# A change to a kernel

A Trainium2 kernel in raw Bass. Each change is traced through the code before it is run; then its result is given, and at the end why.

## The inputs

From the reference program:

~~~python
kernel_name = 'mk_gnn_ffn_d4_gnn_r32_1fc59a'
~~~

The reference program's inputs, by name, type and shape:

~~~text
x: float32 [625, 768]
src: int32 [10000]
dst: int32 [10000]
L0_gnn_W1s: float32 [768, 768]
L0_gnn_b1s: float32 [768]
L0_gnn_W1d: float32 [768, 768]
L0_gnn_b1d: float32 [768]
L0_gnn_attn1: float32 [8, 96]
L0_gnn_ln1_w: float32 [768]
L0_gnn_ln1_b: float32 [768]
L0_gnn_Wos: float32 [768, 768]
L0_gnn_bos: float32 [768]
L0_gnn_Wod: float32 [768, 768]
L0_gnn_bod: float32 [768]
L0_gnn_attno: float32 [1, 768]
L0_gnn_lno_w: float32 [768]
L0_gnn_lno_b: float32 [768]
L0_ffn_w1: float32 [64, 768, 16]
L0_ffn_w2: float32 [768, 64, 16]
L1_gnn_W1: float32 [768, 2048]
L1_gnn_a1_src: float32 [4, 512]
L1_gnn_a1_dst: float32 [4, 512]
L1_gnn_b1: float32 [2048]
L1_gnn_W2: float32 [2048, 768]
L1_gnn_a2_src: float32 [1, 768]
L1_gnn_a2_dst: float32 [1, 768]
L1_gnn_b2: float32 [768]
L1_ffn_w_router: float32 [8, 768]
L1_ffn_expert_bias: float32 [8]
L1_ffn_Wg: float32 [8, 1536, 768]
L1_ffn_Wu: float32 [8, 1536, 768]
L1_ffn_Wd: float32 [8, 768, 1536]
L1_ffn_sg: float32 [1536, 768]
L1_ffn_su: float32 [1536, 768]
L1_ffn_sd: float32 [768, 1536]
L2_gnn_W1: float32 [768, 768]
L2_gnn_b1: float32 [768]
L2_gnn_W2: float32 [768, 768]
L2_gnn_b2: float32 [768]
L2_ffn_weight: float32 [768, 768]
L3_gnn_W: float32 [64, 64]
L3_gnn_attn_l: float32 [1, 12, 64]
L3_gnn_attn_r: float32 [1, 12, 64]
L3_gnn_W_res: float32 [64, 64]
L3_ffn_Wg: float32 [768, 8]
L3_ffn_W1: float32 [8, 768, 96]
L3_ffn_b1: float32 [8, 96]
L3_ffn_W2: float32 [8, 96, 768]
L3_ffn_b2: float32 [8, 768]
~~~

## The kernel

This version passes the check below. Parts that the changes do not touch are left out, as marked.

~~~python
from contextlib import ExitStack
import concourse.bass as bass
from concourse import mybir
ALU = mybir.AluOpType
ACT = mybir.ActivationFunctionType
AX = mybir.AxisListType.X
F32 = mybir.dt.float32
BF16 = mybir.dt.bfloat16
I32 = mybir.dt.int32
N = 625
P = 125
T = N // P
D = 768
C = D // 128
HALF = D // 2
E = 10000
ET = E // P
RING = 3
SLAB = C * D
NEG = -1.0e30
EPS = 1e-5
SLOPE = 0.2
NCP = 16
KH = 64
# ... lines 25 to 31 stand in the diff
        self.sem, self.n = sem, 0
    def mark(self, ins):
        ins.then_inc(self.sem, 1)
        self.n += 1
        return self.n
    def mark_dma(self, ins):
        ins.then_inc(self.sem, 16)
        self.n += 16
        return self.n
def wait(eng, count, value):
    if value > 0:
        eng.wait_ge(count.sem, value)
def step(eng, count, ins):
    eng.wait_ge(count.sem, count.mark(ins))
class Kit:
    def __init__(self, nc, ctx, a):
        self.nc, self.a = nc, a
        def sb(name, shape, dt=F32):
            return ctx.enter_context(nc.sbuf_tensor(name, shape, dt))
        def count(name):
            return Count(ctx.enter_context(nc.semaphore(name)))
        self.x = sb("x", [P, T, D])
        self.xn = sb("xn", [P, T, D])
        self.xT = sb("xT", [128, C, N])
        self.ring = sb("ring", [128, RING, SLAB])
# ... lines 57 to 62 left out
        self.ident = sb("ident", [128, 128])
        self.ones = sb("ones", [128, 128])
        self.kcol = sb("kcol", [128, NCP])
# ... lines 66 to 72 stand in the diff
        self.emptied = count("psum_emptied")
        self.var_ready = count("var_ready")
        self.std_ready = count("std_ready")
        self.dve_step = count("dve_step")
        self.act_step = count("act_step")
        self.pool_step = count("pool_step")
        self.pe_step = count("pe_step")
        self.act_ready = count("act_ready")
        self.dve_ready = count("dve_ready")
        self.dve_for_pe = count("dve_for_pe")
        self.act_for_pe = count("act_for_pe")
        self.params_in = count("params_in")
        self.stored = count("stored")
        self.slab_in = [count(f"slab_in{i}") for i in range(RING)]
        self.slab_free = count("slab_free")
        self.gathered = [count(f"gathered{i}") for i in range(4)]
# ... lines 89 to 94 stand in the diff
        self.dense = {8: nc.dram_tensor("dense_logits8", (N * N, 8), F32, kind="Internal").ap(),
                      1: nc.dram_tensor("dense_logits1", (N * N, 1), F32, kind="Internal").ap()}
    def reset(self, keep=0):
        self.at = keep
    def carve(self, parts, *shape):
# ... lines 100 to 104 left out
        assert self.at <= self.arena_words, self.at
        if len(shape) == 2:
            v = v.rearrange("p (a b) -> p a b", a=shape[0])
# ... lines 108 to 119 stand in the diff
            self.issued += 1
        self.used_before += uses
    def slab(self, eng, n=0):
        i = self.used + n
        eng.wait_ge(self.slab_in[i % RING].sem, 16 * (i // RING + 1))
        return self.ring[:, i % RING, :]
# ... lines 126 to 128 left out
def plan_slabs(k):
    a = k.a
    def add(ap, parts=128):
        k.slabs.append((ap, parts, ap.shape[1]))
# ... lines 133 to 136 left out
    for h in range(2):
        add(a["L0_ffn_w2"][:, h * 4 * D:(h + 1) * 4 * D])
    for h in range(H_L1):
# ... lines 140 to 149 stand in the diff
        add(a["L3_ffn_W2"][:, h * 4 * D:(h + 1) * 4 * D], F3)
    k.used_before = 0
def halves(ap):
    return ap.rearrange("p (b f) -> p b f", b=2)[:, :, 0:HALF]
# ... lines 154 to 157 left out
def graph_stage(k):
    nc, a = k.nc, k.a
    k.reset()
    iota = k.carve(P, N)
    fill = k.carve(P, 5000)
# ... lines 163 to 168 left out
    ready0, pe0, st0, pool0 = k.dve_for_pe.n, k.pe_step.n, k.stored.n, k.pool_step.n
    dve0 = k.dve_ready.n
    counts_in = []
    with nc.Block() as block:
        @block.sync
        def _(sp):
# ... lines 175 to 178 left out
            sp.wait_ge(k.dve_ready.sem, dve0 + 1)
# ... lines 180 to 183 left out
            sp.wait_ge(k.params_in.sem, k.params_in.n)
            sp.wait_ge(k.stored.sem, k.stored.n)
        @block.gpsimd
        def _(pool):
            step(pool, k.pool_step, pool.iota(iota[:, :], [[1, N]], base=0, channel_multiplier=0,
                                       allow_small_or_imprecise_dtypes=True))
            step(pool, k.pool_step, pool.memset(k.ident[:, :], 0.0))
            step(pool, k.pool_step, pool.affine_select(out=k.ident[:, :], in_=k.ident[:, :], compare_op=ALU.not_equal,
                                                fill=1.0, base=0, pattern=[[-1, 128]], channel_multiplier=1))
            step(pool, k.pool_step, pool.memset(k.ones[:, :], 1.0))
            step(pool, k.pool_step, pool.iota(k.kcol[:, :], [[-1, NCP]], base=-2, channel_multiplier=0,
                                       allow_small_or_imprecise_dtypes=True))
            step(pool, k.pool_step, pool.iota(k.kcol2[0:64, :], [[-2, NCP // 2]], base=-2, channel_multiplier=0,
                                       allow_small_or_imprecise_dtypes=True))
            step(pool, k.pool_step, pool.iota(k.kcol2[64:128, :], [[-2, NCP // 2]], base=-3, channel_multiplier=0,
                                       allow_small_or_imprecise_dtypes=True))
# ... lines 200 to 261 left out
    f0, e0, d0, v0, rs0 = k.filled.n, k.emptied.n, k.dve_for_pe.n, k.var_ready.n, k.std_ready.n
    with nc.Block() as block:
        @block.sync
        def _(sp):
            k.feed(sp, 0)
# ... lines 267 to 287 left out
        def _(act):
            if normalise:
                for t in range(T):
                    deviation(k, act, st[:, t, :], v0 + t + 1)
            for c in range(C):
                act.wait_ge(k.filled.sem, f0 + c + 1)
                k.emptied.mark(act.activation(k.xT[:, c, :].rearrange("p (t n) -> p t n", t=T), tiles(k.ps[:, c % 4, :]), ACT.Copy))
def node_major(pe, out, lhs, w, chunks, cols=D, start=True, stop=True):
    for c in chunks:
        for b in range(2):
            last = pe.matmul(out[0:P, b * 512:b * 512 + cols // 2], lhs(c), w(c)[:, b * cols // 2:(b + 1) * cols // 2],
                             start=start and c == chunks[0], stop=stop and c == chunks[-1])
    return last
def feature_major(pe, out, parts, lhs, rhs, chunks):
    for c in chunks:
        for lo, hi in ((0, 512), (512, N)):
            last = pe.matmul(out[0:parts, lo:hi], lhs(c), rhs(c)[:, lo:hi], start=c == chunks[0], stop=c == chunks[-1])
    return last
# ... lines 306 to 310 left out
    f0, e0, p0 = k.filled.n, k.emptied.n, k.params_in.n
# ... lines 312 to 366 left out
    p0, s0, a0, l0, sc0 = k.params_in.n, k.dve_ready.n, k.act_ready.n, k.logits_ready.n, k.scattered.n
# ... lines 368 to 370 left out
        def _(sp):
            k.params_in.mark_dma(sp.dma_start(attn_b, a[attn][0:P, :]))
            k.feed(sp, 0)
# ... lines 374 to 398 left out
def gat2_dense_stage(k, heads, faug, ln_w, ln_b, last_layer):
# ... lines 400 to 410 left out
    p0 = k.params_in.n
    in0 = [s.n for s in k.dense_in]
    neg0, exp0, tr0, wt0, agg0, e0, el0 = (k.dve_ready.n, k.act_for_pe.n, k.filled.n, k.dve_for_pe.n,
                                           k.pe_step.n, k.emptied.n, k.act_ready.n)
    v0, rs0 = k.var_ready.n, k.std_ready.n
    with nc.Block() as block:
# ... lines 417 to 492 left out
        def _(pe):
            def aggregate(n):
                j, h = n // heads, n % heads
                pe.wait_ge(k.dve_for_pe.sem, wt0 + n + 1)
                if h == 0 and j >= 2:
                    pe.wait_ge(k.emptied.sem, e0 + j - 1)
# ... lines 499 to 508 left out
            for n in range(T * heads):
                j, h = n // heads, n % heads
                pe.wait_ge(k.act_for_pe.sem, exp0 + n + 1)
                if n >= 2:
                    pe.wait_ge(k.dve_for_pe.sem, wt0 + n - 1)
# ... lines 514 to 523 left out
    for heads, bs, bd, attn, w, b, last in ((8, "L0_gnn_b1s", "L0_gnn_b1d", "L0_gnn_attn1", "L0_gnn_ln1_w", "L0_gnn_ln1_b", False),
                                            (1, "L0_gnn_bos", "L0_gnn_bod", "L0_gnn_attno", "L0_gnn_lno_w", "L0_gnn_lno_b", True)):
# ... lines 526 to 536 left out
def spline_stage(k):
    nc, a = k.nc, k.a
    k.reset()
    G = KG * N
# ... lines 541 to 546 stand in the diff
    with nc.Block() as block:
# ... lines 548 to 553 stand in the diff
            for n in range(NG):
                A, B = bufs[:, n % 2, 0, :], bufs[:, n % 2, 1, :]
                dve.wait_ge(k.act_ready.sem, b0 + 2 * n + 1)
                if n >= 2:
                    dve.wait_ge(k.pe_step.sem, e0 + n - 1)
# ... lines 559 to 565 stand in the diff
            act.wait_ge(k.dve_ready.sem, s0 + 1)
            for n, (c, g) in enumerate(groups):
                A, B = bufs[:, n % 2, 0, :], bufs[:, n % 2, 1, :]
                if n >= 2:
                    act.wait_ge(k.dve_for_pe.sem, ba0 + n - 1)
                for i in range(KG):
                    kk = g * KG + i
                    k.act_step.mark(act.activation(A[:, i * N:(i + 1) * N], u[:, c, :], ACT.Abs, bias=k.kcol[:, kk:kk + 1]))
# ... lines 574 to 580 stand in the diff
                if n >= 1:
                    act.wait_ge(k.dve_for_pe.sem, ba0 + n)
# ... lines 583 to 588 stand in the diff
                pool.wait_ge(k.dve_ready.sem, s0 + 2 + n)
                k.pool_step.mark(pool.tensor_tensor(A, A, sq[:, 0, :], ALU.mult))
        @block.tensor
        def _(pe):
            for n, (c, g) in enumerate(groups):
                if n % 12 == 0:
                    w = k.slab(pe).rearrange("p (g k o) -> p g k o", k=KG, o=KH)
                pe.wait_ge(k.dve_for_pe.sem, ba0 + n + 1)
# ... lines 597 to 602 left out
                if n % 12 == 11:
                    pe.wait_ge(k.pe_step.sem, k.pe_step.n)
                    pe.sem_inc(k.slab_free.sem, 1)
# ... lines 606 to 613 left out
    f0, e0, ba0, a0 = k.filled.n, k.emptied.n, k.dve_for_pe.n, k.act_ready.n
    dr0 = k.dve_ready.n
    with nc.Block() as block:
        @block.sync
        def _(sp):
            k.feed(sp, 2)
        @block.scalar
        def _(act):
            act.wait_ge(k.dve_ready.sem, dr0 + 2)
            for i in range(8):
                k.act_step.mark(act.activation(A[:, i, :], u2, ACT.Abs, bias=k.kcol2[:, i:i + 1]))
            act.wait_ge(k.act_step.sem, k.act_step.n)
            k.act_ready.mark(act.activation(A, A, ACT.Relu, bias=k.two[:, :], scale=-1.0))
            act.wait_ge(k.act_ready.sem, k.act_ready.n)
            k.act_ready.mark(act.activation(S, A, ACT.Square))
        @block.vector
        def _(dve):
# ... lines 631 to 640 left out
            for t in range(T):
                dve.wait_ge(k.filled.sem, f0 + t + 1)
                xt = k.x[:, t, :].rearrange("p (b f) -> p b f", b=2)
# ... lines 644 to 660 left out
    ident = k.ident[0:P, 0:P].rearrange("p (o c) -> p o c", o=1).broadcast_to([P, T, P])
    d0, f0, a0, r0 = k.dve_for_pe.n, k.filled.n, k.act_ready.n, k.dve_ready.n
    used = []
    with nc.Block() as block:
        @block.sync
        def _(sp):
            k.feed(sp, 0)
# ... lines 668 to 725 left out
def release_slabs(k, pe, count, n):
    pe.wait_ge(count.sem, count.n)
    pe.sem_inc(k.slab_free.sem, n)
    k.slab_free.n += n
    k.used += n
# ... lines 731 to 734 left out
    f0, e0, p0 = k.filled.n, k.emptied.n, k.params_in.n
# ... lines 736 to 739 left out
        def _(sp):
            for n, v in enumerate((src, dst)):
                rows = a[v][0:P, 0:D] if second else a[v][0:P, h * width:(h + 1) * width]
                k.params_in.mark_dma(sp.dma_start(av[:, n, :], rows))
            k.feed(sp, 3 if second else 1)
# ... lines 745 to 783 left out
    f0, e0, p0, r0, a0, s0 = k.filled.n, k.emptied.n, k.params_in.n, k.dve_ready.n, k.act_ready.n, k.dve_step.n
# ... lines 785 to 787 left out
        def _(sp):
            k.params_in.mark_dma(sp.dma_start(bcol, a["L1_gnn_b1"][:, h * FC:(h + 1) * FC]))
            k.feed(sp, 0)
        @block.tensor
        def _(pe):
            k.filled.mark(feature_major(pe, k.ps[:, 3, :], 128, lambda i: k.ones[0:P, :], lambda i: wt[:, i, :], range(T)))
            for f in range(FC):
                wait(pe, k.emptied, e0 + f - 2 if f >= 3 else 0)
                k.filled.mark(feature_major(pe, k.ps[:, f % 3, :], 128, lambda i: hh[:, i, f * 128:(f + 1) * 128], lambda i: wt[:, i, :], range(T)))
# ... lines 797 to 815 left out
        def _(act):
            for f in range(FC):
                act.wait_ge(k.dve_ready.sem, r0 + f + 1)
                k.act_ready.mark(act.activation(e[:, f % 2, :], e[:, f % 2, :], ACT.Exp))
def add_scaled_stage(k, lhs, rhs, slabs, finish, width=D):
    nc = k.nc
    f0, e0 = k.filled.n, k.emptied.n
    with nc.Block() as block:
        @block.sync
        def _(sp):
            k.feed(sp, slabs)
# ... lines 827 to 836 left out
        def _(dve):
            for t in range(T):
                dve.wait_ge(k.filled.sem, f0 + t + 1)
                finish(dve, t, k.ps[0:P, t % 4, :])
# ... lines 841 to 875 left out
def load_stage(k, loads):
    with k.nc.Block() as block:
        @block.sync
        def _(sp):
            for dst, src in loads:
                k.params_in.mark_dma(sp.dma_start(dst, src))
            sp.wait_ge(k.params_in.sem, k.params_in.n)
            k.feed(sp, 0)
def loops_stage(k, sign):
    with k.nc.Block() as block:
        @block.vector
        def _(dve):
            for t in range(T):
# ... lines 889 to 895 stand in the diff
    sc = k.carve(P, T, X8)
    sel = k.carve(P, T, X8)
    big = k.carve(P, T, X8, X8)
# ... lines 899 to 902 left out
    f0, p0, r0, a0 = k.filled.n, k.params_in.n, k.dve_ready.n, k.act_ready.n
    po0 = k.pool_step.n
    with nc.Block() as block:
        @block.sync
        def _(sp):
            k.params_in.mark_dma(sp.dma_start(wr, a[w_name].rearrange("p (c e) -> p c e", c=C)))
            if bias_name:
                k.params_in.mark_dma(sp.dma_start(bias, a[bias_name][0:P, :]))
            k.feed(sp, 0)
        @block.gpsimd
        def _(pool):
            step(pool, k.pool_step, pool.memset(low, 1.0))
            k.pool_step.mark(pool.affine_select(out=low, in_=low, compare_op=ALU.is_gt, fill=0.0, base=0,
                                                pattern=[[1, X8], [-1, X8]], channel_multiplier=0))
        @block.tensor
        def _(pe):
            pe.wait_ge(k.params_in.sem, p0 + 16 * (2 if bias_name else 1))
# ... lines 920 to 925 left out
        def _(dve):
            def cast(v):
                return v.rearrange("p (t o) -> p t o", o=1).broadcast_to([P, T, X8])
            dve.wait_ge(k.params_in.sem, p0 + 16 * (2 if bias_name else 1))
            dve.wait_ge(k.filled.sem, f0 + 1)
# ... lines 931 to 933 left out
            dve.wait_ge(k.act_ready.sem, a0 + 1)
# ... lines 935 to 941 left out
            dve.wait_ge(k.pool_step.sem, po0 + 2)
            for t in range(T):
                me = sel[:, t, :].rearrange("p (e o) -> p e o", o=1).broadcast_to([P, X8, X8])
                other = sel[:, t, :].rearrange("p (o e) -> p o e", o=1).broadcast_to([P, X8, X8])
                k.dve_step.mark(dve.tensor_tensor(big[:, t], other, me, ALU.is_gt))
                step(dve, k.dve_step, dve.tensor_tensor(bi2[:, t], other, me, ALU.is_equal))
# ... lines 948 to 953 stand in the diff
                step(dve, k.dve_step, dve.tensor_reduce(mx, comb, AX, ALU.add))
                step(dve, k.dve_step, dve.tensor_scalar(mx, mx, 1e-9, None, ALU.add))
                step(dve, k.dve_step, dve.reciprocal(mx, mx))
                step(dve, k.dve_step, dve.tensor_tensor(comb, comb, cast(mx), ALU.mult))
        @block.scalar
# ... lines 959 to 1032 stand in the diff
    with nc.Block() as block:
        @block.sync
        def _(sp):
            k.feed(sp, 1)
        @block.tensor
        def _(pe):
            w = k.slab(pe).rearrange("p (c d) -> p c d", c=C)
            for t in range(T):
                wait(pe, k.emptied, e0 + t - 3 if t >= 4 else 0)
                k.filled.mark(node_major(pe, k.ps[:, t % 4, :], lambda c: k.xT[:, c, t * P:(t + 1) * P], lambda c: w[:, c, :], range(C)))
            release_slabs(k, pe, k.filled, 1)
        @block.scalar
        def _(act):
            k.std_ready.mark(act.activation(dinv, k.deg[:, :], ACT.Sqrt))
        @block.vector
        def _(dve):
            dve.wait_ge(k.std_ready.sem, rs0 + 1)
            step(dve, k.dve_step, dve.reciprocal(dinv, dinv))
            for t in range(T):
                dve.wait_ge(k.filled.sem, f0 + t + 1)
# ... lines 1053 to 1073 left out
def sign_ffn(k):
    nc = k.nc
    norm_stage(k)
    f0, e0, a0 = k.filled.n, k.emptied.n, k.act_for_pe.n
    with nc.Block() as block:
        @block.sync
        def _(sp):
            k.feed(sp, 1)
        @block.scalar
        def _(act):
            w = k.slab(act)
            for c in range(C):
                k.act_for_pe.mark(act.activation(w[:, c * D:(c + 1) * D], w[:, c * D:(c + 1) * D], ACT.Sign))
# ... lines 1087 to 1095 left out
        def _(dve):
            for t in range(T):
                dve.wait_ge(k.filled.sem, f0 + t + 1)
                xt = k.x[:, t, :].rearrange("p (b f) -> p b f", b=2)
                k.emptied.mark(dve.tensor_tensor(xt, halves(k.ps[0:P, t % 4, :]), xt, ALU.add))
# ... lines 1101 to 1112 left out
    f0, e0, p0, s0 = k.filled.n, k.emptied.n, k.params_in.n, k.dve_ready.n
# ... lines 1114 to 1158 left out
        f0 = k.filled.n
        with nc.Block() as block:
            @block.sync
            def _(sp):
                k.feed(sp, 0)
            @block.tensor
            def _(pe):
                for j in range(T):
                    for i in range(T):
                        last = pe.matmul(k.ps[0:P, 3, j * 65:(j + 1) * 65], wt[:, i, j * P:(j + 1) * P], ft[:, i, h, :], start=i == 0, stop=i == T - 1)
                k.filled.mark(last)
# ... lines 1170 to 1180 left out
def ffn3(k, out):
# ... lines 1182 to 1184 left out
    comb = k.carve(P, T, EXPERTS)
# ... lines 1186 to 1190 left out
    hid = k.carve(F3, EXPERTS, N)
    b1 = k.carve(F3, EXPERTS)
    b2 = k.carve(EXPERTS, D)
    f0, e0, p0, d0, a0, h0, r0, s0 = (k.filled.n, k.emptied.n, k.params_in.n, k.dve_for_pe.n, k.act_ready.n, k.pe_step.n,
                                      k.dve_ready.n, k.stored.n)
    ident = k.ident[0:P, 0:P].rearrange("p (o c) -> p o c", o=1).broadcast_to([P, T, P])
    with nc.Block() as block:
# ... lines 1198 to 1209 left out
        def _(dve):
# ... lines 1211 to 1223 left out
            for t in range(T):
                dve.wait_ge(k.filled.sem, f0 + 2 + EXPERTS + t)
                xt = k.x[:, t, :].rearrange("p (b f) -> p b f", b=2)
                k.emptied.mark(dve.tensor_tensor(xt, halves(k.ps[0:P, (2, 3, 0)[t % 3], :]), xt, ALU.add))
        @block.tensor
        def _(pe):
# ... lines 1230 to 1241 left out
            pe.wait_ge(k.dve_step.sem, marks_h[EXPERTS - 1])
            pe.wait_ge(k.params_in.sem, p0 + 32)
            for t in range(T):
                if t == 3:
                    pe.wait_ge(k.emptied.sem, e0 + 1)
                if t == 4:
                    pe.wait_ge(k.emptied.sem, e0 + 2)
                slot = (2, 3, 0)[t % 3]
# ... lines 1250 to 1253 left out
        def _(act):
            act.wait_ge(k.params_in.sem, p0 + 32)
            for e in range(EXPERTS):
                act.wait_ge(k.filled.sem, f0 + 2 + e)
                k.act_ready.mark(act.activation(hid[:, e, :], k.ps[0:F3, 0, 0:N], ACT.Silu, bias=b1[:, e:e + 1]))
def network(nc, a, out, upto=99):
    with ExitStack() as ctx:
# ... lines 1261 to 1270 left out
        else:
            with nc.Block() as block:
                @block.sync
                def _(sp):
                    k.stored.mark_dma(sp.dma_start(out.rearrange("(t p) d -> p t d", p=P), k.x[:, :, :]))
                    sp.wait_ge(k.stored.sem, k.stored.n)
                    for s in k.slab_in:
                        pass
                    for i in range(max(0, k.issued - RING), k.issued):
                        sp.wait_ge(k.slab_in[i % RING].sem, 16 * (i // RING + 1))
def moe(k):
# ... lines 1282 to 1291 stand in the diff
        return np.ascontiguousarray(w.reshape(i // 128, 128, o).transpose(1, 0, 2).reshape(128, -1))
    def rows(v):
        return np.ascontiguousarray(np.broadcast_to(v.reshape(1, -1), (128, v.size)))
    def cols(v):
        return np.ascontiguousarray(v.reshape(-1, 128).T)
    def halved(w):
        h = w.shape[1] // 2
        return np.concatenate([chunked(w[:, :h]), chunked(w[:, h:])], axis=1)
# ... lines 1300 to 1302 left out
    for n in ("L0_gnn_b1s", "L0_gnn_b1d", "L0_gnn_attn1", "L0_gnn_ln1_w", "L0_gnn_ln1_b", "L0_gnn_bos", "L0_gnn_bod", "L0_gnn_attno",
              "L0_gnn_lno_w", "L0_gnn_lno_b", "L1_gnn_a1_src", "L1_gnn_a1_dst", "L1_gnn_a2_src", "L1_gnn_a2_dst", "L1_gnn_b2",
              "L1_ffn_expert_bias", "L2_gnn_b1", "L2_gnn_b2", "L3_gnn_attn_l", "L3_gnn_attn_r"):
        o[n] = rows(x[n])
    o["L1_gnn_b1"] = cols(x["L1_gnn_b1"])
# ... lines 1308 to 1317 stand in the diff
    o["L3_ffn_Wg"] = chunked(x["L3_ffn_Wg"])
    o["L3_ffn_W1"] = chunked(x["L3_ffn_W1"].transpose(1, 0, 2).reshape(768, 768))
    o["L3_ffn_b1"] = np.ascontiguousarray(x["L3_ffn_b1"].T)
# ... lines 1321 to 1327 stand in the diff
    from concourse import mybir as _mybir
    from concourse.bass_utils import run_bass_kernel_spmd as _run
    nc = _bacc.Bacc("TRN2", target_bir_lowering=False, num_devices=1)
# ... lines 1331 to 1339 left out
~~~

## The check

Each version is built for the chip and then run in the instruction-level simulator with its race detector on. The run must end, and the outputs must be finite and agree with the reference within bounds. A version can fail by a data race, a semaphore race, a deadlock, NaN or inf, wrong values, a read of memory that it has not written, or a refusal by the build. The simulator fills memory that was never written with NaN and refuses most reads of bytes that still belong to an earlier tile. The race detector takes semaphore waits and drains, with what follows from them, as order. Queue order serves between TensorE's matmuls and transposes, except in the row-tile case below; on another engine it does not order a compute instruction's write after an earlier compute instruction's read, whatever the distance. It also counts as data races, when nothing orders them, two engines on one PSUM bank and 32-partition quadrant, reads included; two matmuls from different row tiles of one tiling mode into one bank and quadrant; and two Pool instructions in which different Q7 cores both read or both write the same 16 partitions, the cores being counted from each operand's start partition. A wait on an engine's compute instruction covers its earlier compute instructions. Most reads of SBUF or PSUM bytes last written under another tensor's name are refused, padding included.

## Change 1, to the kernel above

~~~diff
--- before.py
+++ after.py
@@ -25,7 +25,10 @@
 KG = 4
 H_L0, H_L1, H_L3 = 8, 4, 12
 HID1 = 512
-FF, FFC, EXPERTS = 1536, 12, 8
+FF, EXPERTS = 1536, 8
+SIX = 6
+BLOCKS = 5
+LIST = 128 * BLOCKS
 F3 = 96
 class Count:
     def __init__(self, sem):
@@ -66,7 +69,7 @@
         self.kcol2 = sb("kcol2", [128, NCP // 2])
         self.two = sb("two", [128, 1])
         self.eps = sb("eps", [128, 1])
-        self.arena_words = 20700
+        self.arena_words = 20600
         self.arena = sb("arena", [128, self.arena_words])
         self.ps = ctx.enter_context(nc.psum_tensor("ps", [128, 4, 1024], F32))
         self.filled = count("psum_filled")
@@ -89,6 +92,16 @@
         self.scattered = count("scattered")
         self.logits_ready = count("logits_ready")
         self.dense_in = [count(f"dense_in{i}") for i in range(2)]
+        self.pe_down = count("expert_outputs")
+        self.rows_turned = count("rows_turned")
+        self.y_out = [[count(f"y_out{e}_{b}") for b in range(BLOCKS)] for e in range(2)]
+        self.xn_d = nc.dram_tensor("xn_rows", (N, D), F32, kind="Internal").ap()
+        self.y_d = nc.dram_tensor("expert_rows", (EXPERTS * LIST, D), F32, kind="Internal").ap()
+        self.lists = nc.dram_tensor("expert_lists", (EXPERTS * LIST, 1), F32, kind="Internal").ap()
+        self.slot = sb("slot", [P, 2, T], I32)
+        self.weight = sb("weight", [P, 2, T])
+        self.idx = sb("idx", [128, EXPERTS * BLOCKS], I32)
+        self.need = sb("need", [1, EXPERTS], I32)
         self.slabs, self.issued, self.used = [], 0, 0
         self.fs_d = nc.dram_tensor("fs_rows", (N, D), F32, kind="Internal").ap()
         self.fd_d = nc.dram_tensor("fd_rows", (N, D), F32, kind="Internal").ap()
@@ -108,12 +121,16 @@
         elif len(shape) == 3:
             v = v.rearrange("p (a b c) -> p a b c", a=shape[0], b=shape[1])
         return v
-    def feed(self, sp, uses):
+    def feed(self, sp, uses, freed=None):
+        first = self.used_before
         self.will_use = self.used_before + uses
         while self.issued < min(len(self.slabs), self.will_use + RING - 1):
             i = self.issued
             src, parts, words = self.slabs[i]
-            if i >= RING:
+            if i >= RING and freed and i - RING >= first:
+                count, value = freed(i - RING - first)
+                sp.wait_ge(count.sem, value)
+            elif i >= RING:
                 sp.wait_ge(self.slab_free.sem, i - RING + 1)
             dst = self.ring[0:parts, i % RING, 0:words]
             self.slab_in[i % RING].mark_dma(sp.dma_start(dst, src))
@@ -140,10 +157,9 @@
         add(a["L1_gnn_W1"][:, h * C * HID1:(h + 1) * C * HID1])
     for c0, c1 in ((0, 6), (6, 12), (12, 16)):
         add(a["L1_gnn_W2"][:, c0 * D:c1 * D])
-    for e in range(EXPERTS + 1):
-        for half in range(2):
-            for w in (("L1_ffn_sg", "L1_ffn_su", "L1_ffn_sd") if e == EXPERTS else ("L1_ffn_Wg", "L1_ffn_Wu", "L1_ffn_Wd")):
-                add(a[w][:, half * SLAB:(half + 1) * SLAB] if e == EXPERTS else a[w][e][:, half * SLAB:(half + 1) * SLAB])
+    for q in range(EXPERTS + 1):
+        for n in range(SIX):
+            add(a["L1_ffn_shared"][n] if q == 0 else a["L1_ffn_experts"][q - 1, n])
     for w in ("L2_gnn_W1", "L2_gnn_W2", "L2_ffn_weight", "L3_ffn_W1"):
         add(a[w])
     for h in range(2):
@@ -541,6 +557,8 @@
     u = k.carve(128, C, N)
     bufs = k.carve(128, 2, 2, G)
     sq = k.carve(128, 2, G)
+    zero = k.carve(128, D)
+    z0 = k.pool_step.n
     groups = [(c, g) for c in range(C) for g in range(NCP // KG)]
     NG = len(groups)
     f0, s0, b0, ba0, act0, po0, e0 = k.filled.n, k.dve_ready.n, k.act_ready.n, k.dve_for_pe.n, k.act_step.n, k.pool_step.n, k.pe_step.n
@@ -548,6 +566,11 @@
         @block.sync
         def _(sp):
             k.feed(sp, 2)
+            sp.wait_ge(k.pool_step.sem, z0 + 1)
+            for c in range(0, EXPERTS * BLOCKS, BLOCKS):
+                k.stored.mark_dma(sp.dma_start(k.y_d.rearrange("(c p) d -> p c d", p=128)[:, c:c + BLOCKS, :],
+                                               zero.rearrange("p (o d) -> p o d", o=1).broadcast_to([128, BLOCKS, D])))
+            sp.wait_ge(k.stored.sem, k.stored.n)
         @block.vector
         def _(dve):
             k.dve_ready.mark(dve.tensor_scalar(u, k.xT[:, :, :], 1.0 / STEP_H, -RMIN / STEP_H + DEGREE, ALU.mult, ALU.add))
@@ -559,7 +582,7 @@
                 k.dve_ready.mark(dve.tensor_scalar(B, A, -1.0, 0.0, ALU.add, ALU.max))
                 dve.wait_ge(k.act_ready.sem, b0 + 2 * n + 2)
                 step(dve, k.dve_step, dve.scalar_tensor_tensor(B, sq[:, 1, :], -4.0, B, ALU.mult, ALU.mult))
-                dve.wait_ge(k.pool_step.sem, po0 + n + 1)
+                dve.wait_ge(k.pool_step.sem, po0 + n + 2)
                 k.dve_for_pe.mark(dve.tensor_tensor(B, A, B, ALU.add))
         @block.scalar
         def _(act):
@@ -574,7 +597,7 @@
                 act.wait_ge(k.act_step.sem, k.act_step.n)
                 k.act_ready.mark(act.activation(A, A, ACT.Relu, bias=k.two[:, :], scale=-1.0))
                 if n >= 1:
-                    act.wait_ge(k.pool_step.sem, po0 + n)
+                    act.wait_ge(k.pool_step.sem, po0 + n + 1)
                 act.wait_ge(k.act_ready.sem, k.act_ready.n)
                 k.act_step.mark(act.activation(sq[:, 0, :], A, ACT.Square))
                 act.wait_ge(k.dve_ready.sem, s0 + 2 + n)
@@ -583,6 +606,7 @@
                 k.act_ready.mark(act.activation(sq[:, 1, :], B, ACT.Square))
         @block.gpsimd
         def _(pool):
+            step(pool, k.pool_step, pool.memset(zero, 0.0))
             for n in range(NG):
                 A = bufs[:, n % 2, 0, :]
                 pool.wait_ge(k.act_step.sem, act0 + (KG + 1) * (n + 1))
@@ -889,7 +913,7 @@
                 d = k.cT[:, t, t * P:(t + 1) * P]
                 k.dve_step.mark(dve.scalar_tensor_tensor(d, k.ident[0:P, 0:P], sign, d, ALU.mult, ALU.add))
             k.dve_step.mark(dve.tensor_scalar(k.deg[:, :], k.deg[:, :], sign, None, ALU.add))
-def route_stage(k, w_name, comb, bias_name, top):
+def route_stage(k, w_name, comb, bias_name, top, rank=None):
     nc, a = k.nc, k.a
     X8 = EXPERTS
     wr = k.carve(128, C, X8)
@@ -948,6 +972,8 @@
                 step(dve, k.dve_step, dve.tensor_tensor(bi2[:, t], bi2[:, t], low, ALU.mult))
                 step(dve, k.dve_step, dve.tensor_tensor(big[:, t], big[:, t], bi2[:, t], ALU.add))
                 step(dve, k.dve_step, dve.tensor_reduce(sel[:, t, :], big[:, t], AX, ALU.add))
+            if rank is not None:
+                k.dve_step.mark(dve.tensor_copy(rank, sel))
             step(dve, k.dve_step, dve.tensor_scalar(sel, sel, float(top), None, ALU.is_lt))
             step(dve, k.dve_step, dve.tensor_tensor(comb, sel, sc, ALU.mult))
             if top > 1:
@@ -959,74 +985,278 @@
         def _(act):
             act.wait_ge(k.dve_ready.sem, r0 + 1)
             k.act_ready.mark(act.activation(sc, sc, ACT.Exp))
-def swiglu_stage(k, comb):
+def dispatch_stage(k, rank, comb, slot, weight, idx, need):
     nc = k.nc
-    hid = k.carve(128, 2, C, N)
-    sg = k.carve(128, 2, N)
-    HC = C
-    units = [(e, half) for e in range(EXPERTS + 1) for half in range(2)]
-    f0, e0, a0, h0, ff0, st0 = k.filled.n, k.emptied.n, k.act_ready.n, k.dve_for_pe.n, k.pe_step.n, k.dve_step.n
+    X8 = EXPERTS
+    mask = k.carve(P, T, X8)
+    pos = k.carve(P, T, X8)
+    pick = k.carve(P, 2, T * X8)
+    base = k.carve(P, X8)
+    tri = k.carve(P, P)
+    node = k.carve(P, T)
+    zero = k.carve(128, EXPERTS * BLOCKS)
+    slotf = k.carve(P, 2, T)
+    listed = k.carve(EXPERTS * BLOCKS, 128)
+    r0, f0, po0, st0, sc0, p0, x0 = k.dve_for_pe.n, k.filled.n, k.pool_step.n, k.stored.n, k.scattered.n, k.params_in.n, k.dve_ready.n
+    with nc.Block() as block:
+        @block.sync
+        def _(sp):
+            k.stored.mark_dma(sp.dma_start(k.xn_d.rearrange("(t p) d -> p t d", p=P), k.xn[:, :, :]))
+            sp.wait_ge(k.pool_step.sem, po0 + 1)
+            k.stored.mark_dma(sp.dma_start(k.lists.rearrange("(p c) o -> p (c o)", p=128), zero))
+            sp.wait_ge(k.stored.sem, k.stored.n)
+            sp.wait_ge(k.scattered.sem, sc0 + 16 * 2 * T)
+            k.params_in.mark_dma(sp.dma_start(listed, k.lists.rearrange("(c p) o -> c (p o)", p=128)))
+            k.feed(sp, 0)
+        @block.gpsimd
+        def _(pool):
+            step(pool, k.pool_step, pool.memset(zero, 0.0))
+            step(pool, k.pool_step, pool.iota(node, [[P, T]], base=0, channel_multiplier=1, allow_small_or_imprecise_dtypes=True))
+            step(pool, k.pool_step, pool.iota(base, [[LIST, X8]], base=0, channel_multiplier=0, allow_small_or_imprecise_dtypes=True))
+            step(pool, k.pool_step, pool.memset(tri, 1.0))
+            step(pool, k.pool_step, pool.affine_select(out=tri, in_=tri, compare_op=ALU.is_gt, fill=0.0, base=0,
+                                                       pattern=[[1, P]], channel_multiplier=-1))
+            pool.wait_ge(k.dve_ready.sem, x0 + 1)
+            pool.wait_ge(k.stored.sem, st0 + 32)
+            for c in range(2):
+                for t in range(T):
+                    k.scattered.mark_dma(pool.indirect_dma_start(
+                        k.lists, bass.IndirectOffsetOnAxis(ap=slot[:, c, t:t + 1], axis=0), node[:, t:t + 1], None))
+            pool.wait_ge(k.scattered.sem, k.scattered.n)
+        @block.vector
+        def _(dve):
+            k.dve_for_pe.mark(dve.tensor_scalar(mask, rank, 2.0, None, ALU.is_lt))
+            dve.wait_ge(k.filled.sem, f0 + 1)
+            dve.wait_ge(k.pool_step.sem, po0 + 3)
+            k.dve_step.mark(dve.tensor_copy(need[0:1, :], k.ps[0:1, 1, 0:X8]))
+            step(dve, k.dve_step, dve.tensor_tensor(pos, k.ps[0:P, 0, 0:T * X8].rearrange("p (t e) -> p t e", t=T),
+                                                    base.rearrange("p (o e) -> p o e", o=1).broadcast_to([P, T, X8]), ALU.add))
+            for c in range(2):
+                a, b = (pick[:, i, :].rearrange("p (t e) -> p t e", t=T) for i in range(2))
+                step(dve, k.dve_step, dve.tensor_scalar(a, rank, float(c), None, ALU.is_equal))
+                step(dve, k.dve_step, dve.tensor_tensor(b, a, pos, ALU.mult))
+                step(dve, k.dve_step, dve.tensor_reduce(slotf[:, c, :], b, AX, ALU.add))
+                step(dve, k.dve_step, dve.tensor_tensor(b, a, comb, ALU.mult))
+                step(dve, k.dve_step, dve.tensor_reduce(weight[:, c, :], b, AX, ALU.add))
+            k.dve_ready.mark(dve.tensor_copy(slot, slotf))
+            dve.wait_ge(k.filled.sem, f0 + 2)
+            k.dve_step.mark(dve.tensor_copy(idx, k.ps[:, 2, 0:EXPERTS * BLOCKS]))
+        @block.tensor
+        def _(pe):
+            pe.wait_ge(k.dve_for_pe.sem, r0 + 1)
+            pe.wait_ge(k.pool_step.sem, po0 + 5)
+            for t in range(T):
+                for i in range(t + 1):
+                    pe.matmul(k.ps[0:P, 0, t * X8:(t + 1) * X8], k.ones[0:P, 0:P] if i < t else tri, mask[:, i, :],
+                              start=i == 0, stop=i == t, skip_group_check=True)
+            for i in range(T):
+                last = pe.matmul(k.ps[0:1, 1, 0:X8], k.ones[0:P, 0:1], mask[:, i, :], start=i == 0, stop=i == T - 1)
+            k.filled.mark(last)
+            pe.wait_ge(k.params_in.sem, p0 + 16)
+            k.filled.mark(pe.transpose(k.ps[:, 2, 0:EXPERTS * BLOCKS], listed, k.ident[0:EXPERTS * BLOCKS, 0:EXPERTS * BLOCKS]))
+def either(eng, cond, counts, work):
+    if cond is None:
+        work()
+        return
+    before = [c.n for c in counts]
+    with eng.If(cond):
+        work()
+    with eng.Else():
+        for c, n in zip(counts, before):
+            wait(eng, c, n)
+            eng.sem_inc(c.sem, c.n - n)
+def experts_stage(k, slot, weight, idx, need):
+    nc = k.nc
+    HS = FF // SIX
+    XT = k.carve(128, 2, BLOCKS * C * 128)
+    Y = k.carve(128, 2, BLOCKS * D)
+    rows = k.carve(128, 2, D)
+    sg = k.carve(128, 2, HS)
+    hid = k.carve(128, 2, HS)
+    hidT = k.carve(128, 2, HS)
+    units = [(q, s, b) for q in range(EXPERTS + 1) for s in range(SIX) for b in range(BLOCKS)]
     NU = len(units)
-    with nc.Block() as block:
-        @block.sync
-        def _(sp):
-            k.feed(sp, 3 * NU)
-        @block.tensor
-        def _(pe):
-            def down(n):
-                wd = k.slab(pe).rearrange("p (c d) -> p c d", c=C)
-                for t in range(T):
-                    if t == 0:
-                        pe.wait_ge(k.dve_for_pe.sem, h0 + HC * (n + 1))
-                    q = n * T + t
-                    if q >= 2:
-                        pe.wait_ge(k.dve_step.sem, st0 + q - 1)
-                    last = node_major(pe, k.ps[:, 2 + q % 2, :], lambda c: hid[:, n % 2, c, t * P:(t + 1) * P], lambda c: wd[:, c, :], range(C))
-                    if t == T - 1:
-                        pass
-                    k.pe_step.mark(last)
-                release_slabs(k, pe, k.pe_step, 1)
-            for n in range(NU):
-                wg = k.slab(pe, 0).rearrange("p (c d) -> p c d", c=C)
-                wu = k.slab(pe, 1).rearrange("p (c d) -> p c d", c=C)
-                for f in range(HC):
-                    q = n * HC + f
-                    if q >= 1:
-                        pe.wait_ge(k.act_ready.sem, a0 + q)
-                    feature_major(pe, k.ps[:, 0, :], 128, lambda c: wg[:, c, f * 128:(f + 1) * 128], lambda c: k.xT[:, c, :], range(C)).then_inc(k.filled.sem, 1)
-                    k.filled.n += 1
-                    if q >= 1:
-                        pe.wait_ge(k.dve_for_pe.sem, h0 + q)
-                    k.filled.mark(feature_major(pe, k.ps[:, 1, :], 128, lambda c: wu[:, c, f * 128:(f + 1) * 128], lambda c: k.xT[:, c, :], range(C)))
-                release_slabs(k, pe, k.filled, 2)
-                down(n)
+    up, tr, down, silu, hidden, copied, added = (k.filled, k.pe_step, k.pe_down, k.act_ready, k.dve_for_pe, k.act_for_pe, k.emptied)
+    up0, tr0, down0, silu0, hidden0, copied0, added0 = (c.n for c in (up, tr, down, silu, hidden, copied, added))
+    turned, xt_ready = k.rows_turned, k.act_step
+    turned0, xt0 = turned.n, xt_ready.n
+    in0 = [g.n for g in k.gathered]
+    take0 = k.dve_ready.n
+    psum_up = [k.ps[:, 0, 0:512], k.ps[:, 0, 512:1024]]
+    psum_tr = [k.ps[:, 1, 0:2 * 128], k.ps[:, 1, 512:512 + 2 * 128]]
+    def parts(q):
+        return P if q == 0 else 128
+    def reach(eng):
+        return [eng.value_load(need[0:1, e:e + 1]) for e in range(EXPERTS)]
+    def cond(lengths, q, b):
+        return None if q == 0 else lengths[q - 1] > 128 * b
+    with nc.Block() as block:
+        @block.sync
+        def _(sp):
+            k.feed(sp, SIX * (EXPERTS + 1), lambda i: (down, down0 + BLOCKS * (i + 1)))
+        @block.gpsimd
+        def _(pool):
+            for q in range(EXPERTS):
+                if True:
+                    for b in range(BLOCKS):
+                        g = q * BLOCKS + b
+                        def gather():
+                            if g >= 2:
+                                pool.wait_ge(turned.sem, turned0 + g - 1)
+                            k.gathered[g % 2].mark_dma(pool.indirect_dma_start(
+                                rows[:, g % 2, :], None, k.xn_d, bass.IndirectOffsetOnAxis(ap=idx[:, g:g + 1], axis=0)))
+                        gather()
+            for b in range(BLOCKS):
+                for e in range(2):
+                    pool.wait_ge(k.y_out[e][b].sem, 16 * EXPERTS // 2)
+            for n in range(2 * T):
+                if n >= 2:
+                    pool.wait_ge(k.dve_ready.sem, take0 + n - 1)
+                k.gathered[n % 2].mark_dma(pool.indirect_dma_start(
+                    rows[0:P, n % 2, :], None, k.y_d, bass.IndirectOffsetOnAxis(ap=slot[:, n // T, n % T:n % T + 1], axis=0)))
+        @block.tensor
+        def _(pe):
+            n_list = reach(pe)
+            slab = None
+            for n in range(NU + 2):
+                if n < NU:
+                    q, s, b = units[n]
+                    M = parts(q)
+                    if b == 0:
+                        slab = k.slab(pe, q * SIX + s)
+                    w = slab[:, 0:C * 2 * HS].rearrange("p (c f) -> p c f", c=C)
+                    def up_work():
+                        if s == 0 and q > 0:
+                            pe.wait_ge(xt_ready.sem, xt0 + (q - 1) * BLOCKS + b + 1)
+                        if n >= 2:
+                            pe.wait_ge(hidden.sem, hidden0 + n - 1)
+                        for c in range(C):
+                            x = k.xT[:, c, b * P:(b + 1) * P] if q == 0 else XT[:, q % 2, (b * C + c) * 128:(b * C + c + 1) * 128]
+                            last = pe.matmul(psum_up[n % 2][0:M, :], x, w[:, c, :], start=c == 0, stop=c == C - 1)
+                        up.mark(last)
+                    either(pe, cond(n_list, q, b), [up], up_work)
+                if 1 <= n <= NU:
+                    m = n - 1
+                    q, s, b = units[m]
+                    M = parts(q)
+                    def turn_work():
+                        pe.wait_ge(hidden.sem, hidden0 + m + 1)
+                        if m >= 2:
+                            pe.wait_ge(copied.sem, copied0 + m - 1)
+                        for i in range(2):
+                            last = pe.transpose(psum_tr[m % 2][:, i * 128:i * 128 + M], hid[0:M, m % 2, i * 128:(i + 1) * 128], k.ident[0:M, 0:M])
+                        tr.mark(last)
+                    either(pe, cond(n_list, q, b), [tr], turn_work)
+                if n >= 2:
+                    m = n - 2
+                    q, s, b = units[m]
+                    M = parts(q)
+                    wd = k.ring[:, (k.used + q * SIX + s) % RING, C * 2 * HS:].rearrange("p (i d) -> p i d", i=2)
+                    def down_work():
+                        pe.wait_ge(copied.sem, copied0 + m + 1)
+                        if m >= 1:
+                            pe.wait_ge(added.sem, added0 + m)
+                        for i in range(2):
+                            for h in range(2):
+                                last = pe.matmul(k.ps[0:M, 2, h * 512:h * 512 + HALF], hidT[:, m % 2, i * 128:i * 128 + M], wd[:, i, h * HALF:(h + 1) * HALF],
+                                                 start=i == 0, stop=i == 1)
+                        down.mark(last)
+                    either(pe, cond(n_list, q, b), [down], down_work)
+                if n < NU:
+                    q, s, b = units[n]
+                    if b == BLOCKS - 1 and s < BLOCKS and q < EXPERTS:
+                        g = q * BLOCKS + s
+                        pe.wait_ge(k.gathered[g % 2].sem, in0[g % 2] + 16 * (g // 2 + 1))
+                        def rows_work():
+                            wait(pe, xt_ready, xt0 + g if g else 0)
+                            for c in range(C):
+                                last = pe.transpose(k.ps[:, 3, c * 128:(c + 1) * 128], rows[:, g % 2, c * 128:(c + 1) * 128], k.ident[:, :])
+                            turned.mark(last)
+                        either(pe, cond(n_list, q + 1, s), [turned], rows_work)
+            pe.wait_ge(down.sem, down.n)
+            pe.sem_inc(k.slab_free.sem, SIX * (EXPERTS + 1))
+            k.slab_free.n += SIX * (EXPERTS + 1)
+            k.used += SIX * (EXPERTS + 1)
         @block.scalar
         def _(act):
-            for q in range(NU * HC):
-                act.wait_ge(k.filled.sem, f0 + 2 * q + 1)
-                if q >= 2:
-                    act.wait_ge(k.dve_for_pe.sem, h0 + q - 1)
-                k.act_ready.mark(act.activation(sg[:, q % 2, :], k.ps[:, 0, 0:N], ACT.Silu))
-        @block.vector
-        def _(dve):
-            def outputs(n):
-                e = units[n][0]
-                for t in range(T):
-                    dve.wait_ge(k.pe_step.sem, ff0 + n * T + t + 1)
-                    xt = k.x[:, t, :].rearrange("p (b f) -> p b f", b=2)
-                    c = comb[:, t, e:e + 1] if e < EXPERTS else 1.0
-                    if n >= 1:
-                        dve.wait_ge(k.dve_step.sem, st0 + (n - 1) * T + t + 1)
-                    k.dve_step.mark(dve.scalar_tensor_tensor(xt, halves(k.ps[0:P, 2 + (n * T + t) % 2, :]), c, xt, ALU.mult, ALU.add))
-            for n in range(NU):
-                for f in range(HC):
-                    q = n * HC + f
-                    dve.wait_ge(k.act_ready.sem, a0 + q + 1)
-                    dve.wait_ge(k.filled.sem, f0 + 2 * q + 2)
-                    if n >= 2 and f == 0:
-                        dve.wait_ge(k.pe_step.sem, ff0 + (n - 1) * T)
-                    k.dve_for_pe.mark(dve.tensor_tensor(hid[:, n % 2, f, :], sg[:, q % 2, :], k.ps[:, 1, 0:N], ALU.mult))
-                outputs(n)
+            n_list = reach(act)
+            def write_rows(q):
+                for b in range(BLOCKS):
+                    def write():
+                        act.wait_ge(added.sem, added0 + (q * SIX + SIX - 1) * BLOCKS + b + 1)
+                        r = (q - 1) * LIST + b * 128
+                        wait(act, k.y_out[q % 2][b], k.y_out[q % 2][b].n)
+                        k.y_out[q % 2][b].mark_dma(act.dma_start(k.y_d[r:r + 128, :], Y[:, q % 2, b * D:(b + 1) * D]))
+                    either(act, cond(n_list, q, b), [k.y_out[q % 2][b]], write)
+            for n in range(NU + 1):
+                if n % (SIX * BLOCKS) == BLOCKS and n > 2 * BLOCKS + SIX * BLOCKS:
+                    write_rows(n // (SIX * BLOCKS) - 1)
+                if n < NU:
+                    q, s, b = units[n]
+                    M = parts(q)
+                    def silu_work():
+                        act.wait_ge(up.sem, up0 + n + 1)
+                        if n >= 2:
+                            act.wait_ge(hidden.sem, hidden0 + n - 1)
+                        silu.mark(act.activation(sg[0:M, n % 2, :], psum_up[n % 2][0:M, 0:HS], ACT.Silu))
+                    either(act, cond(n_list, q, b), [silu], silu_work)
+                if n >= 1:
+                    m = n - 1
+                    q, s, b = units[m]
+                    M = parts(q)
+                    def copy_work():
+                        act.wait_ge(tr.sem, tr0 + m + 1)
+                        if m >= 2:
+                            act.wait_ge(down.sem, down0 + m - 1)
+                        o = hidT[:, m % 2, :].rearrange("p (i t) -> p i t", i=2)[:, :, 0:M]
+                        copied.mark(act.activation(o, psum_tr[m % 2].rearrange("p (i t) -> p i t", i=2)[:, :, 0:M], ACT.Copy))
+                    either(act, cond(n_list, q, b), [copied], copy_work)
+                if n < NU:
+                    q, s, b = units[n]
+                    if b == BLOCKS - 1 and s < BLOCKS and q < EXPERTS:
+                        g = q * BLOCKS + s
+                        def xt_work():
+                            act.wait_ge(turned.sem, turned0 + g + 1)
+                            xt_ready.mark(act.activation(XT[:, (q + 1) % 2, s * C * 128:(s + 1) * C * 128], k.ps[:, 3, 0:C * 128], ACT.Copy))
+                        either(act, cond(n_list, q + 1, s), [xt_ready], xt_work)
+            write_rows(EXPERTS)
+        @block.vector
+        def _(dve):
+            n_list = reach(dve)
+            for n in range(NU + 2):
+                if n < NU:
+                    q, s, b = units[n]
+                    M = parts(q)
+                    def hidden_work():
+                        dve.wait_ge(silu.sem, silu0 + n + 1)
+                        if n >= 2:
+                            dve.wait_ge(tr.sem, tr0 + n - 1)
+                        hidden.mark(dve.tensor_tensor(hid[0:M, n % 2, :], sg[0:M, n % 2, :], psum_up[n % 2][0:M, HS:2 * HS], ALU.mult))
+                    either(dve, cond(n_list, q, b), [hidden], hidden_work)
+                if n >= 2:
+                    m = n - 2
+                    q, s, b = units[m]
+                    M = parts(q)
+                    def add_work():
+                        dve.wait_ge(down.sem, down0 + m + 1)
+                        wait(dve, added, added0 + m if m else 0)
+                        out = halves(k.ps[0:M, 2, :])
+                        if q == 0:
+                            y = k.x[:, b, :].rearrange("p (h f) -> p h f", h=2)
+                        else:
+                            y = Y[:, q % 2, b * D:(b + 1) * D].rearrange("p (h f) -> p h f", h=2)
+                        if q > 0 and s == 0:
+                            if q >= 3:
+                                dve.wait_ge(k.y_out[q % 2][b].sem, 16 * ((q - 1) // 2))
+                            added.mark(dve.tensor_copy(y, out))
+                        else:
+                            added.mark(dve.tensor_tensor(y, y, out, ALU.add))
+                    either(dve, cond(n_list, q, b), [added], add_work)
+            for n in range(2 * T):
+                dve.wait_ge(k.gathered[n % 2].sem, in0[n % 2] + 16 * (EXPERTS * BLOCKS // 2) + 16 * (n // 2 + 1))
+                c, t = n // T, n % T
+                wait(dve, k.dve_ready, k.dve_ready.n)
+                k.dve_ready.mark(dve.scalar_tensor_tensor(k.x[:, t, :], rows[0:P, n % 2, :], weight[:, c, t:t + 1], k.x[:, t, :], ALU.mult, ALU.add))
 def gcn_project_stage(k, hs, dinv):
     nc = k.nc
     f0, e0, rs0 = k.filled.n, k.emptied.n, k.std_ready.n
@@ -1282,10 +1512,13 @@
     norm_stage(k)
     k.reset()
     comb = k.carve(P, T, EXPERTS)
+    rank = k.carve(P, T, EXPERTS)
     keep = k.at
-    route_stage(k, "L1_ffn_w_router", comb, "L1_ffn_expert_bias", 2)
+    route_stage(k, "L1_ffn_w_router", comb, "L1_ffn_expert_bias", 2, rank)
     k.reset(keep)
-    swiglu_stage(k, comb)
+    dispatch_stage(k, rank, comb, k.slot[:, :, :], k.weight[:, :, :], k.idx[:, :], k.need[:, :])
+    k.reset()
+    experts_stage(k, k.slot[:, :, :], k.weight[:, :, :], k.idx[:, :], k.need[:, :])
 def layouts(np, x):
     def chunked(w):
         i, o = w.shape
@@ -1308,10 +1541,13 @@
     o["L0_ffn_w1"] = np.ascontiguousarray(x["L0_ffn_w1"].reshape(64, 6, 128, 16).transpose(2, 1, 3, 0).reshape(128, -1))
     o["L0_ffn_w2"] = np.ascontiguousarray(x["L0_ffn_w2"].reshape(768, 64, 8, 2).transpose(3, 1, 2, 0).reshape(128, -1))
     o["L1_gnn_W1"] = np.concatenate([chunked(x["L1_gnn_W1"][:, h * 512:(h + 1) * 512]) for h in range(4)], axis=1)
-    for n in ("L1_ffn_Wg", "L1_ffn_Wu"):
-        o[n] = np.stack([halved(w.T) for w in x[n]])
-    o["L1_ffn_Wd"] = np.stack([chunked(w.T) for w in x["L1_ffn_Wd"]])
-    o["L1_ffn_sg"], o["L1_ffn_su"], o["L1_ffn_sd"] = halved(x["L1_ffn_sg"].T), halved(x["L1_ffn_su"].T), chunked(x["L1_ffn_sd"].T)
+    def sixths(g, u, d):
+        def half(w):
+            return w.reshape(6, 256, 6, 128).transpose(0, 3, 2, 1)
+        gu = np.concatenate([half(g), half(u)], axis=3).reshape(6, 128, -1)
+        return np.concatenate([gu, d.T.reshape(6, 2, 128, 768).transpose(0, 2, 1, 3).reshape(6, 128, -1)], axis=2)
+    o["L1_ffn_experts"] = np.stack([sixths(g, u, d) for g, u, d in zip(x["L1_ffn_Wg"], x["L1_ffn_Wu"], x["L1_ffn_Wd"])])
+    o["L1_ffn_shared"] = sixths(x["L1_ffn_sg"], x["L1_ffn_su"], x["L1_ffn_sd"])
     o["L1_ffn_w_router"] = chunked(x["L1_ffn_w_router"].T)
     o["L2_ffn_weight"] = chunked(x["L2_ffn_weight"].T)
     o["L3_gnn_W"], o["L3_gnn_W_res"] = np.ascontiguousarray(x["L3_gnn_W"].T), np.ascontiguousarray(x["L3_gnn_W_res"].T)
@@ -1321,7 +1557,7 @@
     o["L3_ffn_W2"] = np.ascontiguousarray(x["L3_ffn_W2"].transpose(1, 0, 2).reshape(96, -1))
     o["L3_ffn_b2"] = x["L3_ffn_b2"]
     return o
-UPTO = 8
+UPTO = 99
 def kernel(**inputs):
     import numpy as _np
     import concourse.bacc as _bacc
~~~

### Trace

1. Hunks in order.
 - Constants: `FFC` goes; `SIX = 6`, `BLOCKS = 5`, `LIST = 640` arrive.
 - `arena_words` goes from 20700 to 20600. New semaphores are `pe_down`, `rows_turned` and ten `y_out`. New DRAM tensors are `xn_d`, `y_d` and `lists`. New SBUF tensors are `slot`, `weight`, `idx` and `need`.
 - `feed` gains `freed`, another semaphore to wait on before a ring slot is refilled.
 - `plan_slabs`: 54 slabs, shared expert first.
 - `spline_stage`: a `zero` tile, one more Pool step, eight DMAs that zero `y_d`, and shifted `pool_step` waits.
 - `route_stage`: an optional copy of `sel` to `rank`.
 - `dispatch_stage`: uses `ps` 0, 1 and 2, scatters to `lists`, and builds `slot`, `weight`, `idx` and `need`.
 - `either` and `experts_stage` replace `swiglu_stage`.
 - `moe`, `layouts` and `UPTO` are adapted.

2. Space. The arena loses 400 bytes per partition. The new tensors take 40 + 40 + 160 + 32 = 272, so the sum shrinks. The spline carve is 3750 + 10000 + 5000 + 768 = 19518 words. The experts carve is 7680 + 7680 + 1536 + 3·512 = 18432. Both are below 20600.

3. Slab layout. Gate and up take C·2·HS = 6·512 = 3072 words and down takes 2·768 = 1536, for a sum of 4608 = SLAB. `half` gives (6,128,6,256). The concatenation gives 512 columns per chunk, gate first. `silu_work` reads 0:HS and `hidden_work` reads HS:2·HS, which agrees.

4. Spline counts. `po0` equals `z0`, and the memset makes z0+1. Pool unit n ends at po0+n+2. DVE waits `po0 + n + 2`. ScalarE, before it overwrites `sq[:, 0, :]`, waits `po0 + n + 1`, which is unit n-1. The DMAs wait z0+1 and are themselves awaited through `k.stored`. These agree.

5. Route hunk. The last instruction before it is `step(dve, k.dve_step, dve.tensor_reduce(sel[:, t, :], ...))`, which is awaited. So the read in `k.dve_step.mark(dve.tensor_copy(rank, sel))` is ordered after the writes of `sel`. `mark` only attaches an increment and does not wait. The next instruction is `step(dve, k.dve_step, dve.tensor_scalar(sel, sel, float(top), None, ALU.is_lt))`, which writes all of `sel`. `step` expands to `eng.wait_ge(count.sem, count.mark(ins))`: Python evaluates the argument first, so the instruction is issued and the wait follows it. Is there any wait between the copy's read of `sel` and this write? The two lines are adjacent and none stands between them. Both are on VectorE, and the stated check does not take queue order there as ordering a write after an earlier read. The wait after `tensor_scalar` orders only what comes later. The bytes are the same [P, 5, 8] region. This is an unordered write after read, reached whenever `rank is not None`, which `moe` guarantees.

6. Is some other order implied? The Trainium skill's Vector engine page describes a DRAIN after each op, but says that it does not make a same-engine read-after-write safe. It gives no fence for this pair that the detector would count. No explicit drain stands here either. The neighbouring in-place steps on `sel`, `comb` and `mx` each wait before the next one. The one bare `mark` elsewhere in the loop (`big[:, t]`) and the `step` after it (`bi2[:, t]`) write disjoint buffers. Step 5 stands.

7. Dispatch. `tri` keeps 1 where m - k > 0, so `tri` as stationary operand counts earlier nodes in the block, and `ones` adds whole earlier blocks. The groups for t share one bank but run in sequence on disjoint columns. A `start` clears bits, not data, so the finished groups stay. DVE reads `ps` 0 and 1 after f0+1, while PE next writes `ps` 2, another bank. The c loop reuses `a` and `b` only through `step`. `lists` is zeroed, awaited through `stored`, then scattered. All 160 counts are awaited before `listed` is read. `rank` and `comb` lie below `keep`.

8. `either`. The taken branch marks; the other branch waits for the old value n and adds the same amount, 1 or 16. Both leave the counter at c.n. Whether the builder accepts `eng.If` and `eng.Else` with a comparison on a loaded register is in no printed line.

9. Experts, first trips. At n=0, PE loads slab 0 and writes bank 0. At n=1 it writes bank 1 and then turns unit 0 into bank 2. At n=2, `hidden0 + 1` frees bank 0, and down(0) writes banks 4 and 5 after `copied0 + 1`. A middle trip, n=34: q=1, s=0, b=4 needs xt0+5, and g=4 was turned at q=0, s=4. The last trips, n=270 and 271, run only turn and down work, so PE ends at down0+270. ScalarE and VectorE counts match these.

10. Ring and rows. `freed(i)` asks for `down0 + 5(i+1)`, the last block of that slab, and the slab is last read there. The gather for g waits `turned0 + g - 1`, so g-2 has been turned. `y_out`: at q=3 DVE waits for 16, the store of q=1; at q=4 for 16, the store of q=2. `write_rows` fires at n = 65, 95, ... 245 for q = 1..7, then for q = 8 at the end, so each of the ten semaphores reaches 64. Pool waits for exactly 64. No cycle appears.

11. Final loop. Each DVE accumulation into `k.x` is preceded by `wait(dve, k.dve_ready, k.dve_ready.n)`. The gathers wait `take0 + n - 1` before reusing `rows`. `gathered` has 20 earlier uses per slot, matching `16 * (EXPERTS * BLOCKS // 2)`. This closes.

12. Weighing. Counts, layouts and space hold in the traced parts. The one ordering gap is in `route_stage`: `tensor_copy(rank, sel)` is marked but not awaited before `tensor_scalar` overwrites `sel`. It is unconditional, comes before dispatch and experts, and falls under the stated rule for a non-TensorE queue. The only thing that could come sooner is a build refusal of the new control flow, for which nothing printed speaks. The forecast is a data race on `sel`.

Verdict before the run: it fails with a data race (chance of passing: 14 in 100).

### Result

The version passed the check.

## Why change 1 passed

A near version failed with a semaphore race:

~~~text
SemaphoreRace: Activation (I-21271) increments semaphore 128:y_out0 from 16 to 32 and is not ordered after DVE (I-26206)'s wait for it >= 16, which can be met by Activation (I-20656) (incremented it to 16) and also by this update: on hardware the wait may pass after either.
~~~

From that version to this one (the hunks that bear on the fault; 6 others are left out):

~~~diff
--- before.py
+++ after.py
@@ -95,5 +95,5 @@
         self.pe_down = count("expert_outputs")
         self.rows_turned = count("rows_turned")
-        self.y_out = [count(f"y_out{b}") for b in range(BLOCKS)]
+        self.y_out = [[count(f"y_out{e}_{b}") for b in range(BLOCKS)] for e in range(2)]
         self.xn_d = nc.dram_tensor("xn_rows", (N, D), F32, kind="Internal").ap()
         self.y_d = nc.dram_tensor("expert_rows", (EXPERTS * LIST, D), F32, kind="Internal").ap()
@@ -1075,5 +1083,4 @@
     in0 = [g.n for g in k.gathered]
     take0 = k.dve_ready.n
-    y_first = [c.n for c in k.y_out]
     psum_up = [k.ps[:, 0, 0:512], k.ps[:, 0, 512:1024]]
     psum_tr = [k.ps[:, 1, 0:2 * 128], k.ps[:, 1, 512:512 + 2 * 128]]
@@ -1101,5 +1108,6 @@
                         gather()
             for b in range(BLOCKS):
-                pool.wait_ge(k.y_out[b].sem, y_first[b] + 16 * EXPERTS)
+                for e in range(2):
+                    pool.wait_ge(k.y_out[e][b].sem, 16 * EXPERTS // 2)
             for n in range(2 * T):
                 if n >= 2:
@@ -1178,6 +1186,7 @@
                         act.wait_ge(added.sem, added0 + (q * SIX + SIX - 1) * BLOCKS + b + 1)
                         r = (q - 1) * LIST + b * 128
-                        k.y_out[b].mark_dma(act.dma_start(k.y_d[r:r + 128, :], Y[:, q % 2, b * D:(b + 1) * D]))
-                    either(act, cond(n_list, q, b), [k.y_out[b]], write)
+                        wait(act, k.y_out[q % 2][b], k.y_out[q % 2][b].n)
+                        k.y_out[q % 2][b].mark_dma(act.dma_start(k.y_d[r:r + 128, :], Y[:, q % 2, b * D:(b + 1) * D]))
+                    either(act, cond(n_list, q, b), [k.y_out[q % 2][b]], write)
             for n in range(NU + 1):
                 if n % (SIX * BLOCKS) == BLOCKS and n > 2 * BLOCKS + SIX * BLOCKS:
@@ -1239,5 +1248,5 @@
                         if q > 0 and s == 0:
                             if q >= 3:
-                                dve.wait_ge(k.y_out[b].sem, y_first[b] + 16 * (q - 2))
+                                dve.wait_ge(k.y_out[q % 2][b].sem, 16 * ((q - 1) // 2))
                             added.mark(dve.tensor_copy(y, out))
                         else:
~~~

The easiest place to break is the reuse of `Y[:, q % 2, ...]` while an earlier expert's rows are still being stored. In the near version every expert's store for block b incremented the single `y_out[b]`. At q=3 VectorE waited for `y_first[b] + 16 * (q - 2)`, which is 16. The message says that wait can be met by the increment to 16, and also by a later ScalarE-issued update from 16 to 32 that is not ordered after it. By the code, those are the increments of q=1 and q=2 for b=0.

The rule comes from the message: the next increment must be ordered after the wait, or after the increments that the wait counted. The Trainium skill's DMA page gives the hardware reason: two DMAs in flight on one semaphore can fill the count before the first has landed.

This version keeps `k.y_out[q % 2][b]`. On `y_out[1][b]`, q=3 waits for 16, met only by q=1's store. The next increment there is q=3's own store, which waits on `added` for q=3, and so follows the VectorE wait. `wait(act, k.y_out[q % 2][b], k.y_out[q % 2][b].n)` also keeps two stores of one parity and one block b from being in flight together. Each semaphore ends at 4 · 16 = 64, as Pool expects. If a store is skipped, the `Else` branch of `either` adds the same 16, so a later wait of that parity still finds its count.

The trace in hindsight. Step 5 went wrong. It took `k.dve_step.mark(dve.tensor_copy(rank, sel))` followed by `step(dve, k.dve_step, dve.tensor_scalar(sel, sel, float(top), None, ALU.is_lt))` as a race that the check would report, and step 12 built the verdict on it. The pair is as quoted, with no printed wait between, and the stated rule does not order it, yet the run reported nothing. What ordered or excused it is not shown by any line or message. The step assumed that the check reports every such pair. Step 6 supported it with the Vector page's warning about a read after a write, which is a different hazard. The pass says nothing about this pair on a chip.

Step 10 counted the `y_out` totals correctly, and named the store that each wait is meant for. It never asked whether another increment could also meet the q=3 wait, the question that decided the near version. Its own numbers, with the `q % 2` index and the `added` wait in `write`, would have answered it.

To carry over. When double-buffered stores signal by semaphore, check that the next increment on each semaphore is ordered after the wait that guards reuse, or after the increments that the wait counted. An adjacent same-engine overwrite that looks unordered should lower confidence, but it did not settle the outcome here.
